# A change to a kernel

A Trainium2 kernel in raw Bass. Each change is traced through the code before it is run; then its result is given, and at the end why.

## The inputs

From the reference program:

~~~python
kernel_name = 'mk_adj_preln_d1_adj_r2_d83e45'
_drawn_inputs = setup_inputs
def setup_inputs(seed: int=0):
    np.random.seed(seed)
    _w = jnp.asarray
    def _rec_inputs():
        import jax
        import jax.numpy as jnp
        _gk = jax.random.key(seed)
        x = -0.0005207 + 1.001 * jax.random.normal(jax.random.fold_in(_gk, 1), (16, 512, 128), jnp.float32)
        _a = jax.random.bernoulli(jax.random.fold_in(_gk, 2), 0.015625, (16, 512, 512))
        _a = jnp.logical_or(_a, jnp.swapaxes(_a, -1, -2))
        _a = jnp.logical_or(_a, jnp.eye(512, dtype=bool))
        _af = _a.astype(jnp.float32)
        _af = _af * jax.random.uniform(jax.random.fold_in(_gk, 3), (16, 512, 512), jnp.float32, 0.05, 1)
        adj = _af
        return (x, adj)
    x, adj = _rec_inputs()
    def _L0_gnn_setup():
        import jax, jax.numpy as jnp
        import numpy as np
        B, N, F = (8, 512, 128)
        OUT, REL = (128, 16)
        NADJ = 7
        key = jax.random.key(seed)
        k0, k1, k2, k3, k4 = jax.random.split(key, 5)
        features = jax.random.normal(k0, (B, N, F), dtype=jnp.float32)
        A1 = jax.random.uniform(k1, (B, N, N), dtype=jnp.float32)
        A2 = jax.random.uniform(k2, (B, N, N), dtype=jnp.float32)
        W = jax.random.normal(k3, (NADJ, F + REL, OUT), dtype=jnp.float32) * 0.05
        W_edges = jnp.ones((NADJ, REL), dtype=jnp.float32)
        b = jax.random.uniform(k4, (N, OUT), dtype=jnp.float32, minval=-0.05, maxval=0.05)
        return {'features': features, 'A1': A1, 'A2': A2, 'W': W, 'W_edges': W_edges, 'b': b}
    _L0_gnn_all = _L0_gnn_setup()
    _L0_gnn_in = {k: v for k, v in _L0_gnn_all.items() if k in ('W', 'W_edges', 'b')}
    del _L0_gnn_all
    return {'x': x, 'adj': adj, 'L0_gnn_W': _L0_gnn_in['W'], 'L0_gnn_W_edges': _L0_gnn_in['W_edges'], 'L0_gnn_b': _L0_gnn_in['b']}
def setup_inputs(seed=0):
    import zlib
    import numpy as np
    out = dict(_drawn_inputs(seed))
    spreads = {'L0_gnn_W_edges': (1.0, 0.2)}
    factors = {'L0_gnn_b': 7.198}
    for name, (base, spread) in spreads.items():
        noise = np.random.default_rng([zlib.crc32(name.encode()), seed]).standard_normal(out[name].shape)
        drawn = base * np.exp(spread * noise) if base else spread * noise
        out[name] = jnp.asarray(drawn.astype(out[name].dtype))
    for name, factor in factors.items():
        out[name] = (out[name] * factor).astype(out[name].dtype)
    return out
~~~

## The kernel

This version passes the check below.

~~~python
from contextlib import ExitStack
import concourse.bass as bass
from concourse import mybir
ALU = mybir.AluOpType
ACT = mybir.ActivationFunctionType
F32 = mybir.dt.float32
F32R = mybir.dt.float32r
EPS = 1e-5
P = 128
H_RELS = (2, 5, 6)
AT_RELS = (3, 4)
A_RELS = (0, 1)
ORDER = H_RELS + AT_RELS + A_RELS
NPROD = len(ORDER)
NPB = 4
ORDER_A = A_RELS + AT_RELS
WARM_UP = 6
GROUP = 32
DVE_CHUNKS = 2
def gnn_kernel(nc: bass.Bass, x: bass.AP, xT: bass.AP, adj: bass.AP, adjT: bass.AP, W: bass.AP,
               W_edgesT: bass.AP, biasT: bass.AP, outT: bass.AP):
    B, N, F = x.shape
    R, FE, O = W.shape
    REL = FE - F
    C = N // P
    assert F == P and O == P and N == C * P and N <= 512 and C * GROUP == P and R == NPROD and B % 2 == 0 and B >= 6
    x_dram = x.rearrange("b (c p) f -> b p c f", p=P)
    adj_dram = adj.rearrange("b (c p) m -> b p c m", p=P)
    adjT_dram = adjT.rearrange("b (c p) n -> b p c n", p=P)
    with ExitStack() as ctx:
        def sb(name, shape, dt=F32):
            return ctx.enter_context(nc.sbuf_tensor(name, shape, dt))
        def pair(name, shape, dt=F32):
            return [sb(f"{name}{i}", shape, dt) for i in range(2)]
        def bank(name):
            return ctx.enter_context(nc.psum_tensor(name, [P, 512], F32))
        def sem(name):
            return ctx.enter_context(nc.semaphore(name))
        x_sb = pair("x_sb", [P, C, F])
        xT_sb = pair("xT_sb", [P, N])
        adj_sb = pair("adj_sb", [P, C, N])
        adjT_sb = pair("adjT_sb", [P, C, N])
        h = pair("h", [P, C, F])
        h_hi = pair("h_hi", [P, C, F], F32R)
        h_lo = pair("h_lo", [P, C, F], F32R)
        hT_hi = pair("hT_hi", [P, N], F32R)
        hT_lo = pair("hT_lo", [P, N], F32R)
        a_hi = pair("a_hi", [P, C, N], F32R)
        a_lo = pair("a_lo", [P, C, N], F32R)
        aT_hi = pair("aT_hi", [P, C, N], F32R)
        aT_lo = pair("aT_lo", [P, C, N], F32R)
        x_bias = pair("x_bias", [P, N])
        sums = pair("sums", [P, 2, C])
        sum_parts = pair("sum_parts", [P, C, GROUP // 4, 2, 2], F32R)
        sumsT = pair("sumsT", [P, N], F32R)
        best = pair("best", [P, N])
        o_sb = pair("o_sb", [P, N])
        stats = sb("stats", [P, C, 6])
        mean_var = sb("mean_var", [P, C, 2])
        var_eps = sb("var_eps", [P, C])
        std = sb("std", [P, C])
        rstd = sb("rstd", [P, C])
        shift = sb("shift", [P, C])
        table_load = sb("table_load", [P, 1])
        wait_carrier = sb("wait_carrier", [P, 1])
        gT_hi = sb("gT_hi", [P, N], F32R)
        gT_lo = sb("gT_lo", [P, N], F32R)
        g_hi = sb("g_hi", [P, N], F32R)
        g_lo = sb("g_lo", [P, N], F32R)
        ident = sb("ident", [P, P])
        ident_r = sb("ident_r", [P, P], F32R)
        w_sb = sb("w_sb", [P, R, O])
        w_hi = sb("w_hi", [P, R, O], F32R)
        w_lo = sb("w_lo", [P, R, O], F32R)
        w_rel = sb("w_rel", [REL, R, O])
        w_edge = sb("w_edge", [REL, R])
        bias_sb = sb("bias_sb", [P, N])
        c_col = sb("c_col", [P, R])
        c_hi = sb("c_hi", [P, R], F32R)
        c_lo = sb("c_lo", [P, R])
        c_parts = sb("c_parts", [P, 4, C, GROUP // 4, 2, 2])
        c_rows = sb("c_rows", [P, 4, O], F32R)
        bank_gT = bank("bank_gT")
        bank_g = bank("bank_g")
        bank_h = bank("bank_h")
        bank_s = bank("bank_s")
        bank_p = [bank(f"bank_p{i}") for i in range(NPB)]
        x_in = [sem(f"x_in{i}") for i in range(2)]
        xT_in = [sem(f"xT_in{i}") for i in range(2)]
        adj_in = [sem(f"adj_in{i}") for i in range(2)]
        adjT_in = [sem(f"adjT_in{i}") for i in range(2)]
        stored = [sem(f"stored{i}") for i in range(2)]
        adj0_in = [sem(f"adj0_in{c}") for c in range(C)]
        wrel_in = sem("wrel_in")
        w_in = sem("w_in")
        bias_in = sem("bias_in")
        ident_zeroed = sem("ident_zeroed")
        ident_ready = sem("ident_ready")
        w_hi_ready = sem("w_hi_ready")
        w_lo_ready = sem("w_lo_ready")
        c_psum = sem("c_psum")
        c_step = sem("c_step")
        crow_psum = sem("crow_psum")
        crow_ready = sem("crow_ready")
        stats_done = sem("stats_done")
        aggr_done = sem("aggr_done")
        vareps_ready = sem("vareps_ready")
        std_ready = sem("std_ready")
        rstd_ready = sem("rstd_ready")
        shift_ready = sem("shift_ready")
        h_ready = sem("h_ready")
        identr_ready = sem("identr_ready")
        h0hi_ready = sem("h0hi_ready")
        hhi_ready = sem("hhi_ready")
        hlo_ready = sem("hlo_ready")
        xb_ready = sem("xb_ready")
        ahi_ready = sem("ahi_ready")
        alo_dve = sem("alo_dve")
        alo_ready = sem("alo_ready")
        aThi_ready = sem("aThi_ready")
        aTlo_pool = sem("aTlo_pool")
        aTlo_dve = sem("aTlo_dve")
        hT_psum = sem("hT_psum")
        hThi_ready = sem("hThi_ready")
        hTlo_ready = sem("hTlo_ready")
        sumhi_ready = sem("sumhi_ready")
        sumlo_ready = sem("sumlo_ready")
        sumsT_psum = sem("sumsT_psum")
        sumsT_ready = sem("sumsT_ready")
        gT_psum = sem("gT_psum")
        gThi_ready = sem("gThi_ready")
        gTlo_ready = sem("gTlo_ready")
        g_psum = sem("g_psum")
        ghi_ready = sem("ghi_ready")
        glo_ready = sem("glo_ready")
        prod_psum = sem("prod_psum")
        best_begun = sem("best_begun")
        best_done = sem("best_done")
        out_ready = sem("out_ready")
        last_out_ready = sem("last_out_ready")
        NBEST = NPROD - 1
        POOL_CHUNKS = C - DVE_CHUNKS
        FIRST, LAST = 2, B - 2
        def landed(b, q, skipped=0):
            return (b - q) * 8 + 16 * (1 - skipped)
        def pipeline(engine_type, step):
            for b in range(1, FIRST):
                step(b, b % 2, False)
            with nc.Fori(FIRST // 2, LAST // 2, engines=[engine_type], hint_back_edge=True) as two:
                for q in range(2):
                    step(two * 2 + q, q, False)
            for b in range(LAST, B):
                step(b, b % 2, b == B - 1)
        block = ctx.enter_context(nc.Block())
        @block.sync
        def _(sp):
            def load(b, q):
                sp.wait_ge(h_ready, b - 1)
                sp.dma_start(x_sb[q][:, :, :], x_dram[b]).then_inc(x_in[q], 16)
                sp.wait_ge(alo_ready, (b - 1) * C - 1)
                sp.wait_ge(alo_dve, 1)
                sp.dma_start(adj_sb[q][:, :, :], adj_dram[b]).then_inc(adj_in[q], 16)
                sp.wait_ge(aTlo_pool, (b - 1) * POOL_CHUNKS)
                sp.wait_ge(aTlo_dve, (b - 1) * DVE_CHUNKS)
                sp.dma_start(adjT_sb[q][:, :, :], adjT_dram[b]).then_inc(adjT_in[q], 16)
                sp.wait_ge(xb_ready, b - 1)
                sp.dma_start(xT_sb[q][:, :], xT[b]).then_inc(xT_in[q], 16)
            def store(b, q):
                sp.wait_ge(out_ready, b + 1)
                sp.dma_start(outT[b], o_sb[q][:, :]).then_inc(stored[q], 16)
            def step(b, q, last):
                if not (isinstance(b, int) and b + 2 >= B):
                    load(b + 2, q)
                store(b - 1, 1 - q)
            sp.dma_start(x_sb[0][:, :, :], x_dram[0]).then_inc(x_in[0], 16)
            sp.dma_start(w_edge[:, :], W_edgesT).then_inc(wrel_in, 16)
            sp.dma_start(w_rel[:, :, :], W[:, F:, :].rearrange("r d o -> d r o")).then_inc(wrel_in, 16)
            for c in range(C):
                sp.dma_start(adj_sb[0][:, c, :], adj_dram[0][:, c, :]).then_inc(adj0_in[c], 16)
            sp.dma_start(w_sb[:, :, :], W[:, :F, :].rearrange("r f o -> f r o")).then_inc(w_in, 16)
            sp.dma_start(adjT_sb[0][:, :, :], adjT_dram[0]).then_inc(adjT_in[0], 16)
            sp.dma_start(x_sb[1][:, :, :], x_dram[1]).then_inc(x_in[1], 16)
            sp.dma_start(adj_sb[1][:, :, :], adj_dram[1]).then_inc(adj_in[1], 16)
            sp.dma_start(adjT_sb[1][:, :, :], adjT_dram[1]).then_inc(adjT_in[1], 16)
            sp.dma_start(bias_sb[:, :], biasT).then_inc(bias_in, 16)
            sp.dma_start(xT_sb[0][:, :], xT[0]).then_inc(xT_in[0], 16)
            sp.dma_start(xT_sb[1][:, :], xT[1]).then_inc(xT_in[1], 16)
            load(2, 0)
            pipeline(mybir.EngineType.SP, step)
            sp.wait_ge(last_out_ready, 1)
            sp.dma_start(outT[B - 1], o_sb[(B - 1) % 2][:, :]).then_inc(stored[(B - 1) % 2], 16)
            for q in range(2):
                sp.wait_ge(stored[q], 16 * (B // 2))
        @block.gpsimd
        def _(pool):
            def split_adj_lo(b, q, again):
                if again:
                    pool.wait_ge(gT_psum, b - 1)
                for c in range(C if again or b > 0 else C - 1):
                    pool.wait_ge(ahi_ready, b * C + c + 1)
                    nc.gpsimd.tensor_tensor(a_lo[q][:, c, :], adj_sb[q][:, c, :], a_hi[q][:, c, :].bitcast(F32),
                                            ALU.subtract).then_inc(alo_ready, 1)
            def split_adjT_lo(b, q, again):
                if again:
                    pool.wait_ge(g_psum, b - 1)
                for c in range(DVE_CHUNKS, C):
                    pool.wait_ge(aThi_ready, b * C + c + 1)
                    nc.gpsimd.tensor_tensor(aT_lo[q][:, c, :], adjT_sb[q][:, c, :], aT_hi[q][:, c, :].bitcast(F32),
                                            ALU.subtract).then_inc(aTlo_pool, 1)
            def add_bias(b, q, again):
                pool.wait_ge(xT_in[q], landed(b, q))
                if again:
                    pool.wait_ge(out_ready, b - 1)
                nc.gpsimd.tensor_tensor(x_bias[q][:, :], xT_sb[q][:, :], bias_sb[:, :], ALU.add).then_inc(xb_ready, 1)
            def finish(b, q, again):
                pool.wait_ge(xb_ready, b + 1)
                if again:
                    pool.wait_ge(stored[q], landed(b, q, 1))
                pool.wait_ge(best_done, (b + 1) * NBEST)
                nc.gpsimd.tensor_tensor(o_sb[q][:, :], best[q][:, :], x_bias[q][:, :], ALU.add).then_inc(out_ready, 1)
            def step(b, q, last):
                nb, nq = b + 1, 1 - q
                finish(b - 1, nq, not (isinstance(b, int) and b <= 2))
                if not last:
                    split_adj_lo(nb, nq, True)
                    add_bias(nb, nq, True)
                    split_adjT_lo(nb, nq, True)
            nc.gpsimd.memset(ident[:, :], 0.0).then_inc(ident_zeroed, 1)
            pool.wait_ge(ident_zeroed, 1)
            nc.gpsimd.affine_select(out=ident[:, :], in_=ident[:, :], compare_op=ALU.not_equal, fill=1.0,
                                    base=0, pattern=[[-1, P]], channel_multiplier=1).then_inc(ident_ready, 1)
            split_adj_lo(0, 0, False)
            split_adjT_lo(0, 0, False)
            split_adj_lo(1, 1, False)
            split_adjT_lo(1, 1, False)
            pool.wait_ge(bias_in, 16)
            add_bias(0, 0, False)
            add_bias(1, 1, False)
            pipeline(mybir.EngineType.Pool, step)
        @block.scalar
        def _(act):
            def std_of(b):
                act.wait_ge(vareps_ready, b + 1)
                nc.scalar.activation(std[:, :], var_eps[:, :], ACT.Sqrt).then_inc(std_ready, 1)
            def split_adj(b, q, chunks, again):
                for c in chunks:
                    if isinstance(b, int) and b == 0:
                        act.wait_ge(adj0_in[c], 16)
                    elif c == 0:
                        act.wait_ge(adj_in[q], landed(b, q, 1 - q))
                    if again and c == 0:
                        act.wait_ge(gT_psum, b - 1)
                        act.wait_ge(sumlo_ready, b - 1)
                    nc.scalar.activation(a_hi[q][:, c, :], adj_sb[q][:, c, :], ACT.Copy,
                                         accum_out=sums[q][:, 0, c:c + 1]).then_inc(ahi_ready, 1)
            def split_adjT(b, q, chunks, again):
                for c in chunks:
                    if c == 0:
                        act.wait_ge(adjT_in[q], landed(b, q))
                        if again:
                            act.wait_ge(g_psum, b - 1)
                    nc.scalar.activation(aT_hi[q][:, c, :], adjT_sb[q][:, c, :], ACT.Copy,
                                         accum_out=sums[q][:, 1, c:c + 1]).then_inc(aThi_ready, 1)
            def make_h(b, q, again):
                act.wait_ge(shift_ready, b + 1)
                if again:
                    act.wait_ge(hT_psum, b - 1)
                    act.wait_ge(hlo_ready, b - 1)
                for c in range(C):
                    last = nc.scalar.activation(h[q][:, c, :], x_sb[q][:, c, :], ACT.Relu,
                                                bias=shift[:, c:c + 1], scale=rstd[:, c:c + 1])
                last.then_inc(h_ready, 1)
            def split_h(b, q, again):
                act.wait_ge(h_ready, b + 1)
                if again:
                    act.wait_ge(g_psum, b - 1)
                nc.scalar.activation(h_hi[q][:, :, :], h[q][:, :, :], ACT.Copy).then_inc(hhi_ready, 1)
            def split_hT(b, q, again):
                act.wait_ge(hT_psum, b + 1)
                if again:
                    act.wait_ge(prod_psum, (b - 2) * NPROD + len(H_RELS))
                nc.scalar.activation(hT_hi[q][:, :], bank_h[:, 0:N], ACT.Copy).then_inc(hThi_ready, 1)
            def split_gT(b, first):
                act.wait_ge(gT_psum, b + 1)
                if not first:
                    act.wait_ge(prod_psum, b * NPROD - len(A_RELS))
                nc.scalar.activation(gT_hi[:, :], bank_gT[:, 0:N], ACT.Copy).then_inc(gThi_ready, 1)
            def split_g(b, first):
                act.wait_ge(g_psum, b + 1)
                if not first:
                    act.wait_ge(prod_psum, b * NPROD)
                nc.scalar.activation(g_hi[:, :], bank_g[:, 0:N], ACT.Copy).then_inc(ghi_ready, 1)
            def begin_best(b, q, again):
                r = ORDER[0]
                act.wait_ge(prod_psum, b * NPROD + 1)
                if again:
                    act.wait_ge(out_ready, b - 1)
                nc.scalar.activation(best[q][:, :], bank_p[0][:, 0:N], ACT.Identity,
                                     bias=c_col[:, r:r + 1]).then_inc(best_begun, 1)
            def copy_sumsT(b, q, again):
                act.wait_ge(sumsT_psum, b + 1)
                if again:
                    act.wait_ge(prod_psum, (b - 1) * NPROD)
                for c in range(C):
                    rows = slice(c * GROUP, (c + 1) * GROUP)
                    last = nc.scalar.activation(sumsT[q][rows, c * P:(c + 1) * P], bank_s[rows, 0:P], ACT.Copy)
                last.then_inc(sumsT_ready, 1)
            def step(b, q, last):
                nb, nq = b + 1, 1 - q
                if not last:
                    split_adj(nb, nq, range(C), True)
                    split_adjT(nb, nq, range(0, 2), True)
                    std_of(nb)
                split_gT(b, False)
                copy_sumsT(b, q, not (isinstance(b, int) and b < 2))
                begin_best(b, q, not (isinstance(b, int) and b < 2))
                if not last:
                    make_h(nb, nq, True)
                    split_h(nb, nq, True)
                    split_adjT(nb, nq, range(2, 3), True)
                split_g(b, False)
                if not last:
                    split_hT(nb, nq, True)
                    split_adjT(nb, nq, range(3, C), True)
            act.wait_ge(ident_ready, 1)
            nc.scalar.activation(table_load[:, :], ident[:, 0:1], ACT.Sqrt)
            split_adj(0, 0, range(0, 1), False)
            std_of(0)
            make_h(0, 0, False)
            split_adj(0, 0, range(1, C), False)
            split_hT(0, 0, False)
            act.wait_ge(w_in, 16)
            nc.scalar.activation(w_hi[:, :, :], w_sb[:, :, :], ACT.Copy).then_inc(w_hi_ready, 1)
            split_adjT(0, 0, range(C), False)
            split_gT(0, True)
            std_of(1)
            act.wait_ge(c_step, 1)
            begin_best(0, 0, False)
            make_h(1, 1, False)
            split_adj(1, 1, range(0, 1), False)
            split_h(1, 1, False)
            copy_sumsT(0, 0, False)
            split_g(0, True)
            split_adj(1, 1, range(1, C), False)
            split_adjT(1, 1, range(0, 1), False)
            split_hT(1, 1, False)
            split_adjT(1, 1, range(1, C), False)
            pipeline(mybir.EngineType.Activation, step)
        @block.vector
        def _(dve):
            def variance(b, q):
                dve.wait_ge(x_in[q], landed(b, q))
                for c in range(C):
                    last = nc.vector.bn_stats(stats[:, c, :], x_sb[q][:, c, :])
                last.then_inc(stats_done, 1)
                dve.wait_ge(stats_done, b + 1)
                nc.vector.memset(wait_carrier[:, :], 0.0)
                for c in range(C):
                    last = nc.vector.bn_aggr(mean_var[:, c, :], stats[:, c, :])
                last.then_inc(aggr_done, 1)
                dve.wait_ge(aggr_done, b + 1)
                nc.vector.tensor_scalar(var_eps[:, :], mean_var[:, :, 1], EPS, None, ALU.add).then_inc(vareps_ready, 1)
            def scale_and_shift(b, first):
                dve.wait_ge(std_ready, b + 1)
                if not first:
                    dve.wait_ge(h_ready, b)
                nc.vector.reciprocal(rstd[:, :], std[:, :]).then_inc(rstd_ready, 1)
                dve.wait_ge(rstd_ready, b + 1)
                nc.vector.scalar_tensor_tensor(out=shift[:, :], in0=mean_var[:, :, 0], scalar=-1.0, in1=rstd[:, :],
                                               op0=ALU.mult, op1=ALU.mult).then_inc(shift_ready, 1)
            def split_h_lo(b, q):
                dve.wait_ge(hhi_ready, b)
                nc.vector.tensor_tensor(h_lo[q][:, :, :], h[q][:, :, :], h_hi[q][:, :, :].bitcast(F32),
                                        ALU.subtract).then_inc(hlo_ready, 1)
            def split_hT_lo(b, q):
                dve.wait_ge(hThi_ready, b + 1)
                nc.vector.tensor_tensor(hT_lo[q][:, :], bank_h[:, 0:N], hT_hi[q][:, :].bitcast(F32),
                                        ALU.subtract).then_inc(hTlo_ready, 1)
            def split_adjT_lo(b, q):
                for c in range(DVE_CHUNKS):
                    dve.wait_ge(aThi_ready, b * C + c + 1)
                    nc.vector.tensor_tensor(aT_lo[q][:, c, :], adjT_sb[q][:, c, :], aT_hi[q][:, c, :].bitcast(F32),
                                            ALU.subtract).then_inc(aTlo_dve, 1)
            def split_gT_lo(b):
                dve.wait_ge(gThi_ready, b + 1)
                nc.vector.tensor_tensor(gT_lo[:, :], bank_gT[:, 0:N], gT_hi[:, :].bitcast(F32),
                                        ALU.subtract).then_inc(gTlo_ready, 1)
            def split_g_lo(b):
                dve.wait_ge(ghi_ready, b + 1)
                nc.vector.tensor_tensor(g_lo[:, :], bank_g[:, 0:N], g_hi[:, :].bitcast(F32),
                                        ALU.subtract).then_inc(glo_ready, 1)
            def split_sums(b, q, again):
                dve.wait_ge(ahi_ready, (b + 1) * C)
                dve.wait_ge(aThi_ready, (b + 1) * C)
                if again:
                    dve.wait_ge(sumsT_psum, b - 1)
                parts = sum_parts[q]
                s = sums[q][:, :, :].rearrange("p d c -> p c d")
                for copy in range(2):
                    last = nc.vector.tensor_copy(parts[:, :, copy, :, 0], s)
                last.then_inc(sumhi_ready, 1)
                dve.wait_ge(sumhi_ready, b + 1)
                for copy in range(2):
                    last = nc.vector.tensor_tensor(parts[:, :, copy, :, 1], s, parts[:, :, copy, :, 0].bitcast(F32),
                                                   ALU.subtract)
                last.then_inc(sumlo_ready, 1)
            def take_best(b, q, i):
                r = ORDER[i]
                if i == 1:
                    dve.wait_ge(best_begun, b + 1)
                else:
                    dve.wait_ge(best_done, b * NBEST + i - 1)
                dve.wait_ge(prod_psum, b * NPROD + i + 1)
                if r in H_RELS:
                    op = nc.vector.scalar_tensor_tensor(out=best[q][:, :], in0=bank_p[i % NPB][:, 0:N],
                                                        scalar=c_col[:, r:r + 1], in1=best[q][:, :],
                                                        op0=ALU.add, op1=ALU.max)
                else:
                    op = nc.vector.tensor_tensor(best[q][:, :], bank_p[i % NPB][:, 0:N], best[q][:, :], ALU.max)
                op.then_inc(best_done, 1)
            def step(b, q, last):
                nb, nq = b + 1, 1 - q
                if not last:
                    variance(nb, nq)
                    split_adjT_lo(nb, nq)
                    scale_and_shift(nb, False)
                split_gT_lo(b)
                take_best(b, q, 1)
                take_best(b, q, 2)
                if not last:
                    split_h_lo(nb, nq)
                split_g_lo(b)
                take_best(b, q, 3)
                if not last:
                    split_hT_lo(nb, nq)
                take_best(b, q, 4)
                take_best(b, q, 5)
                if not last:
                    split_sums(nb, nq, True)
                take_best(b, q, 6)
            dve.wait_ge(ident_ready, 1)
            nc.vector.tensor_copy(ident_r[:, :], ident[:, :]).then_inc(identr_ready, 1)
            nc.vector.memset(c_parts[:, :, :, :, :, :], 0.0)
            variance(0, 0)
            scale_and_shift(0, True)
            for q in range(2):
                nc.vector.memset(sum_parts[q][:, :, :, :, :].bitcast(F32), 0.0)
                nc.vector.memset(sumsT[q][:, :].bitcast(F32), 0.0)
            dve.wait_ge(c_psum, 1)
            nc.vector.tensor_copy(c_col[:, :], bank_g[:, 0:R]).then_inc(c_step, 1)
            dve.wait_ge(c_step, 1)
            nc.vector.tensor_copy(c_hi[:, :], c_col[:, :]).then_inc(c_step, 1)
            dve.wait_ge(h_ready, 1)
            nc.vector.tensor_copy(h_hi[0][:, :, :], h[0][:, :, :]).then_inc(h0hi_ready, 1)
            dve.wait_ge(h0hi_ready, 1)
            nc.vector.tensor_tensor(h_lo[0][:, :, :], h[0][:, :, :], h_hi[0][:, :, :].bitcast(F32),
                                    ALU.subtract).then_inc(hlo_ready, 1)
            dve.wait_ge(ahi_ready, C)
            nc.vector.tensor_tensor(a_lo[0][:, C - 1, :], adj_sb[0][:, C - 1, :], a_hi[0][:, C - 1, :].bitcast(F32),
                                    ALU.subtract).then_inc(alo_dve, 1)
            dve.wait_ge(c_step, 2)
            nc.vector.tensor_tensor(c_lo[:, :], c_col[:, :], c_hi[:, :].bitcast(F32), ALU.subtract).then_inc(c_step, 1)
            dve.wait_ge(c_step, 3)
            for d, rels in enumerate((A_RELS, AT_RELS)):
                for copy, part in enumerate((c_hi[:, :].bitcast(F32), c_lo[:, :])):
                    for s in range(2):
                        last = nc.vector.tensor_copy(
                            c_parts[:, 2 * d:2 * d + 2, :, copy, d, s],
                            part[:, rels[0]:rels[0] + 2].unsqueeze(2).to_broadcast([P, 2, C]))
            last.then_inc(c_step, 1)
            split_hT_lo(0, 0)
            dve.wait_ge(w_hi_ready, 1)
            nc.vector.tensor_tensor(w_lo[:, :, :], w_sb[:, :, :], w_hi[:, :, :].bitcast(F32),
                                    ALU.subtract).then_inc(w_lo_ready, 1)
            variance(1, 1)
            split_gT_lo(0)
            dve.wait_ge(crow_psum, 1)
            nc.vector.tensor_copy(c_rows[:, :, :], bank_p[NPB - 1][:, :].rearrange("k (r o) -> k r o", r=4)
                                  ).then_inc(crow_ready, 1)
            scale_and_shift(1, False)
            split_adjT_lo(0, 0)
            split_sums(0, 0, False)
            take_best(0, 0, 1)
            take_best(0, 0, 2)
            split_h_lo(1, 1)
            split_g_lo(0)
            take_best(0, 0, 3)
            take_best(0, 0, 4)
            split_hT_lo(1, 1)
            split_adjT_lo(1, 1)
            take_best(0, 0, 5)
            split_sums(1, 1, False)
            take_best(0, 0, 6)
            pipeline(mybir.EngineType.DVE, step)
            dve.wait_ge(xb_ready, B)
            dve.wait_ge(stored[(B - 1) % 2], landed(B - 1, (B - 1) % 2, 1))
            dve.wait_ge(best_done, B * NBEST)
            nc.vector.tensor_tensor(o_sb[(B - 1) % 2][:, :], best[(B - 1) % 2][:, :], x_bias[(B - 1) % 2][:, :],
                                    ALU.add).then_inc(last_out_ready, 1)
        @block.tensor
        def _(pe):
            def transpose_h(b, q, first):
                pe.wait_ge(h_ready, b + 1)
                if not first:
                    pe.wait_ge(hTlo_ready, b)
                for c in range(C):
                    last = nc.tensor.transpose(bank_h[:, c * P:(c + 1) * P], h[q][:, c, :], ident[:, :])
                last.then_inc(hT_psum, 1)
            def transpose_sums(b, q, first):
                if not first:
                    pe.wait_ge(sumsT_ready, b)
                pe.wait_ge(sumlo_ready, b + 1)
                nc.tensor.matmul(bank_s[:, 0:P], sum_parts[q][:, :, :, :, :].rearrange("p e a b c -> p (e a b c)"),
                                 ident_r[:, :], start=True, stop=True).then_inc(sumsT_psum, 1)
            def aggregate_T(b, q, first):
                pe.wait_ge(hlo_ready, b + 1)
                if not first:
                    pe.wait_ge(gTlo_ready, b)
                for c in range(C):
                    pe.wait_ge(ahi_ready, b * C + c + 1)
                    nc.tensor.matmul(bank_gT[:, 0:N], h_hi[q][:, c, :], a_hi[q][:, c, :], start=(c == 0), stop=False)
                    nc.tensor.matmul(bank_gT[:, 0:N], h_lo[q][:, c, :], a_hi[q][:, c, :], start=False, stop=False)
                for c in range(C):
                    if not first:
                        pe.wait_ge(alo_ready, b * C + c)
                    elif c < C - 1:
                        pe.wait_ge(alo_ready, c + 1)
                    else:
                        pe.wait_ge(alo_dve, 1)
                    last = nc.tensor.matmul(bank_gT[:, 0:N], h_hi[q][:, c, :], a_lo[q][:, c, :],
                                            start=False, stop=(c == C - 1))
                last.then_inc(gT_psum, 1)
            def aggregate(b, q, first):
                if not first:
                    pe.wait_ge(glo_ready, b)
                for c in range(C):
                    pe.wait_ge(aThi_ready, b * C + c + 1)
                    nc.tensor.matmul(bank_g[:, 0:N], h_hi[q][:, c, :], aT_hi[q][:, c, :], start=(c == 0), stop=False)
                    nc.tensor.matmul(bank_g[:, 0:N], h_lo[q][:, c, :], aT_hi[q][:, c, :], start=False, stop=False)
                for c in range(C):
                    if c < DVE_CHUNKS:
                        pe.wait_ge(aTlo_dve, b * DVE_CHUNKS + c + 1)
                    else:
                        pe.wait_ge(aTlo_pool, b * POOL_CHUNKS + c - DVE_CHUNKS + 1)
                    last = nc.tensor.matmul(bank_g[:, 0:N], h_hi[q][:, c, :], aT_lo[q][:, c, :],
                                            start=False, stop=(c == C - 1))
                last.then_inc(g_psum, 1)
            def product(b, q, i, first):
                r = ORDER[i]
                dst = bank_p[i % NPB][:, 0:N]
                if i == NPB:
                    pe.wait_ge(best_begun, b + 1)
                elif i > NPB:
                    pe.wait_ge(best_done, b * NBEST + i - NPB)
                elif not first:
                    pe.wait_ge(best_done, b * NBEST)
                if r in H_RELS:
                    pe.wait_ge(hTlo_ready, b + 1)
                    hi, lo = hT_hi[q], hT_lo[q]
                elif r in AT_RELS:
                    pe.wait_ge(gTlo_ready, b + 1)
                    hi, lo = gT_hi, gT_lo
                else:
                    pe.wait_ge(glo_ready, b + 1)
                    hi, lo = g_hi, g_lo
                nc.tensor.matmul(dst, w_hi[:, r, :], hi[:, :], start=True, stop=False)
                nc.tensor.matmul(dst, w_lo[:, r, :], hi[:, :], start=False, stop=False)
                last = nc.tensor.matmul(dst, w_hi[:, r, :], lo[:, :], start=False, stop=(r in H_RELS))
                if r not in H_RELS:
                    pe.wait_ge(sumsT_ready, b + 1)
                    last = nc.tensor.matmul(dst, c_rows[:, ORDER_A.index(r), :], sumsT[q][:, :],
                                            start=False, stop=True)
                last.then_inc(prod_psum, 1)
            def step(b, q, last):
                nb, nq = b + 1, 1 - q
                aggregate_T(b, q, False)
                transpose_sums(b, q, False)
                for i in range(3):
                    product(b, q, i, False)
                aggregate(b, q, False)
                if not last:
                    transpose_h(nb, nq, False)
                for i in range(3, NPROD):
                    product(b, q, i, False)
            pe.wait_ge(ident_ready, 1)
            for _ in range(WARM_UP):
                nc.tensor.matmul(bank_p[0][:, 0:P], ident[:, :], ident[:, :], start=True, stop=True)
            pe.wait_ge(wrel_in, 32)
            for r in range(R):
                last = nc.tensor.matmul(bank_g[:, r:r + 1], w_rel[:, r, :], w_edge[:, r:r + 1], start=True, stop=True)
            last.then_inc(c_psum, 1)
            for _ in range(2):
                nc.tensor.matmul(bank_p[0][:, 0:P], ident[:, :], ident[:, :], start=True, stop=True)
            transpose_h(0, 0, True)
            for _ in range(1):
                nc.tensor.matmul(bank_p[0][:, 0:P], ident[:, :], ident[:, :], start=True, stop=True)
            aggregate_T(0, 0, True)
            pe.wait_ge(c_step, 4)
            for k in range(4):
                turn = nc.tensor.transpose(bank_p[NPB - 1][:, k * P:(k + 1) * P],
                                           c_parts[:, k, :, :, :, :].rearrange("p e a b c -> p (e a b c)"),
                                           ident[:, :])
            turn.then_inc(crow_psum, 1)
            pe.wait_ge(w_lo_ready, 1)
            for i in range(3):
                product(0, 0, i, True)
            aggregate(0, 0, True)
            pe.wait_ge(identr_ready, 1)
            transpose_sums(0, 0, True)
            transpose_h(1, 1, False)
            pe.wait_ge(crow_ready, 1)
            for i in range(3, NPROD):
                product(0, 0, i, True)
            pipeline(mybir.EngineType.PE, step)
def kernel(x, adj, L0_gnn_W, L0_gnn_W_edges, L0_gnn_b):
    import numpy as np
    import concourse.bacc as bacc
    from concourse.bass_utils import run_bass_kernel_spmd
    batch, nodes, features = x.shape
    given = {
        "x": np.ascontiguousarray(x),
        "xT": np.ascontiguousarray(np.transpose(x, (0, 2, 1))),
        "adj": np.ascontiguousarray(adj),
        "adjT": np.ascontiguousarray(np.transpose(adj, (0, 2, 1))),
        "W": np.ascontiguousarray(L0_gnn_W),
        "W_edgesT": np.ascontiguousarray(np.transpose(L0_gnn_W_edges)),
        "biasT": np.ascontiguousarray(np.transpose(L0_gnn_b)),
    }
    nc = bacc.Bacc("TRN2", target_bir_lowering=False, num_devices=1)
    arrays, args = {}, []
    for name, a in given.items():
        arrays[f"in_{name}_dram"] = a
        args.append(nc.dram_tensor(f"in_{name}_dram", a.shape, mybir.dt.from_np(a.dtype), kind="ExternalInput").ap())
    args.append(nc.dram_tensor("out_0_dram", (batch, features, nodes), F32, kind="ExternalOutput").ap())
    gnn_kernel(nc, *args)
    r = run_bass_kernel_spmd(nc, [arrays], core_ids=[0])
    return np.ascontiguousarray(np.transpose(r.results[0]["out_0_dram"], (0, 2, 1)))
~~~

## The check

Each version is built for the chip and then run in the instruction-level simulator with its race detector on. The run must end, and the outputs must be finite and agree with the reference within bounds. A version can fail by a data race, a semaphore race, a deadlock, NaN or inf, wrong values, a read of memory that it has not written, or a refusal by the build. The simulator fills memory that was never written with NaN and refuses most reads of bytes that still belong to an earlier tile.

## Change 1, to the kernel above

~~~diff
--- before.py
+++ after.py
@@ -85,19 +85,24 @@
         bank_h = bank("bank_h")
         bank_s = bank("bank_s")
         bank_p = [bank(f"bank_p{i}") for i in range(NPB)]
+        x0_in = [sem(f"x0_in{i}") for i in range(2)]
         x_in = [sem(f"x_in{i}") for i in range(2)]
         xT_in = [sem(f"xT_in{i}") for i in range(2)]
         adj_in = [sem(f"adj_in{i}") for i in range(2)]
         adjT_in = [sem(f"adjT_in{i}") for i in range(2)]
         stored = [sem(f"stored{i}") for i in range(2)]
         adj0_in = [sem(f"adj0_in{c}") for c in range(C)]
+        adjT0_in = [sem(f"adjT0_in{c}") for c in range(C)]
         wrel_in = sem("wrel_in")
-        w_in = sem("w_in")
+        wh_in = sem("wh_in")
+        wa_in = sem("wa_in")
         bias_in = sem("bias_in")
         ident_zeroed = sem("ident_zeroed")
         ident_ready = sem("ident_ready")
+        parts_zeroed = sem("parts_zeroed")
         w_hi_ready = sem("w_hi_ready")
-        w_lo_ready = sem("w_lo_ready")
+        wh_lo_ready = sem("wh_lo_ready")
+        wa_lo_ready = sem("wa_lo_ready")
         c_psum = sem("c_psum")
         c_step = sem("c_step")
         crow_psum = sem("crow_psum")
@@ -110,6 +115,8 @@
         shift_ready = sem("shift_ready")
         h_ready = sem("h_ready")
         identr_ready = sem("identr_ready")
+        h0_scaled = sem("h0_scaled")
+        h0_ready = sem("h0_ready")
         h0hi_ready = sem("h0hi_ready")
         hhi_ready = sem("hhi_ready")
         hlo_ready = sem("hlo_ready")
@@ -139,6 +146,8 @@
         out_ready = sem("out_ready")
         last_out_ready = sem("last_out_ready")
         NBEST = NPROD - 1
+        NH = len(H_RELS)
+        HALF = C // 2
         POOL_CHUNKS = C - DVE_CHUNKS
         FIRST, LAST = 2, B - 2
         def landed(b, q, skipped=0):
@@ -156,6 +165,7 @@
         def _(sp):
             def load(b, q):
                 sp.wait_ge(h_ready, b - 1)
+                sp.wait_ge(h0_scaled, 1)
                 sp.dma_start(x_sb[q][:, :, :], x_dram[b]).then_inc(x_in[q], 16)
                 sp.wait_ge(alo_ready, (b - 1) * C - 1)
                 sp.wait_ge(alo_dve, 1)
@@ -172,13 +182,20 @@
                 if not (isinstance(b, int) and b + 2 >= B):
                     load(b + 2, q)
                 store(b - 1, 1 - q)
-            sp.dma_start(x_sb[0][:, :, :], x_dram[0]).then_inc(x_in[0], 16)
+            for i in range(2):
+                half = slice(i * C // 2, (i + 1) * C // 2)
+                sp.dma_start(x_sb[0][:, half, :], x_dram[0][:, half, :]).then_inc(x0_in[i], 16)
             sp.dma_start(w_edge[:, :], W_edgesT).then_inc(wrel_in, 16)
             sp.dma_start(w_rel[:, :, :], W[:, F:, :].rearrange("r d o -> d r o")).then_inc(wrel_in, 16)
             for c in range(C):
                 sp.dma_start(adj_sb[0][:, c, :], adj_dram[0][:, c, :]).then_inc(adj0_in[c], 16)
-            sp.dma_start(w_sb[:, :, :], W[:, :F, :].rearrange("r f o -> f r o")).then_inc(w_in, 16)
-            sp.dma_start(adjT_sb[0][:, :, :], adjT_dram[0]).then_inc(adjT_in[0], 16)
+            w_dram = W[:, :F, :].rearrange("r f o -> f r o")
+            sp.dma_start(w_sb[:, 0:1, :], w_dram[:, 2:3, :]).then_inc(wh_in, 16)
+            sp.dma_start(w_sb[:, 1:3, :], w_dram[:, 5:7, :]).then_inc(wh_in, 16)
+            for c in range(C):
+                sp.dma_start(adjT_sb[0][:, c, :], adjT_dram[0][:, c, :]).then_inc(adjT0_in[c], 16)
+            sp.dma_start(w_sb[:, 3:5, :], w_dram[:, 3:5, :]).then_inc(wa_in, 16)
+            sp.dma_start(w_sb[:, 5:7, :], w_dram[:, 0:2, :]).then_inc(wa_in, 16)
             sp.dma_start(x_sb[1][:, :, :], x_dram[1]).then_inc(x_in[1], 16)
             sp.dma_start(adj_sb[1][:, :, :], adj_dram[1]).then_inc(adj_in[1], 16)
             sp.dma_start(adjT_sb[1][:, :, :], adjT_dram[1]).then_inc(adjT_in[1], 16)
@@ -229,8 +246,15 @@
             pool.wait_ge(ident_zeroed, 1)
             nc.gpsimd.affine_select(out=ident[:, :], in_=ident[:, :], compare_op=ALU.not_equal, fill=1.0,
                                     base=0, pattern=[[-1, P]], channel_multiplier=1).then_inc(ident_ready, 1)
+            for q in range(2):
+                nc.gpsimd.memset(sum_parts[q][:, :, :, :, :].bitcast(F32), 0.0)
+                last = nc.gpsimd.memset(sumsT[q][:, :].bitcast(F32), 0.0)
+            last.then_inc(parts_zeroed, 1)
             split_adj_lo(0, 0, False)
             split_adjT_lo(0, 0, False)
+            pool.wait_ge(w_hi_ready, 2)
+            nc.gpsimd.tensor_tensor(w_lo[:, NH:, :], w_sb[:, NH:, :], w_hi[:, NH:, :].bitcast(F32),
+                                    ALU.subtract).then_inc(wa_lo_ready, 1)
             split_adj_lo(1, 1, False)
             split_adjT_lo(1, 1, False)
             pool.wait_ge(bias_in, 16)
@@ -255,8 +279,10 @@
                                          accum_out=sums[q][:, 0, c:c + 1]).then_inc(ahi_ready, 1)
             def split_adjT(b, q, chunks, again):
                 for c in chunks:
-                    if c == 0:
-                        act.wait_ge(adjT_in[q], landed(b, q))
+                    if isinstance(b, int) and b == 0:
+                        act.wait_ge(adjT0_in[c], 16)
+                    elif c == 0:
+                        act.wait_ge(adjT_in[q], landed(b, q, 1 - q))
                         if again:
                             act.wait_ge(g_psum, b - 1)
                     nc.scalar.activation(aT_hi[q][:, c, :], adjT_sb[q][:, c, :], ACT.Copy,
@@ -317,41 +343,52 @@
                 if not last:
                     make_h(nb, nq, True)
                     split_h(nb, nq, True)
+                split_g(b, False)
+                if not last:
                     split_adjT(nb, nq, range(2, 3), True)
-                split_g(b, False)
-                if not last:
                     split_hT(nb, nq, True)
                     split_adjT(nb, nq, range(3, C), True)
             act.wait_ge(ident_ready, 1)
             nc.scalar.activation(table_load[:, :], ident[:, 0:1], ACT.Sqrt)
+            std_of(0)
             split_adj(0, 0, range(0, 1), False)
-            std_of(0)
-            make_h(0, 0, False)
+            act.wait_ge(shift_ready, 1)
+            for c in range(HALF):
+                last = nc.scalar.activation(h[0][:, c, :], x_sb[0][:, c, :], ACT.Relu,
+                                            bias=shift[:, c:c + 1], scale=rstd[:, c:c + 1])
+            last.then_inc(h_ready, 1)
             split_adj(0, 0, range(1, C), False)
             split_hT(0, 0, False)
-            act.wait_ge(w_in, 16)
-            nc.scalar.activation(w_hi[:, :, :], w_sb[:, :, :], ACT.Copy).then_inc(w_hi_ready, 1)
+            act.wait_ge(wh_in, 32)
+            nc.scalar.activation(w_hi[:, :NH, :], w_sb[:, :NH, :], ACT.Copy).then_inc(w_hi_ready, 1)
             split_adjT(0, 0, range(C), False)
             split_gT(0, True)
+            act.wait_ge(wa_in, 32)
+            nc.scalar.activation(w_hi[:, NH:, :], w_sb[:, NH:, :], ACT.Copy).then_inc(w_hi_ready, 1)
             std_of(1)
             act.wait_ge(c_step, 1)
             begin_best(0, 0, False)
             make_h(1, 1, False)
+            split_h(1, 1, False)
             split_adj(1, 1, range(0, 1), False)
-            split_h(1, 1, False)
             copy_sumsT(0, 0, False)
             split_g(0, True)
             split_adj(1, 1, range(1, C), False)
-            split_adjT(1, 1, range(0, 1), False)
             split_hT(1, 1, False)
-            split_adjT(1, 1, range(1, C), False)
+            split_adjT(1, 1, range(C), False)
             pipeline(mybir.EngineType.Activation, step)
         @block.vector
         def _(dve):
             def variance(b, q):
-                dve.wait_ge(x_in[q], landed(b, q))
-                for c in range(C):
-                    last = nc.vector.bn_stats(stats[:, c, :], x_sb[q][:, c, :])
+                if isinstance(b, int) and b == 0:
+                    for c in range(C):
+                        if c % HALF == 0:
+                            dve.wait_ge(x0_in[c // HALF], 16)
+                        last = nc.vector.bn_stats(stats[:, c, :], x_sb[0][:, c, :])
+                else:
+                    dve.wait_ge(x_in[q], landed(b, q, 1 - q))
+                    for c in range(C):
+                        last = nc.vector.bn_stats(stats[:, c, :], x_sb[q][:, c, :])
                 last.then_inc(stats_done, 1)
                 dve.wait_ge(stats_done, b + 1)
                 nc.vector.memset(wait_carrier[:, :], 0.0)
@@ -443,23 +480,33 @@
             nc.vector.memset(c_parts[:, :, :, :, :, :], 0.0)
             variance(0, 0)
             scale_and_shift(0, True)
-            for q in range(2):
-                nc.vector.memset(sum_parts[q][:, :, :, :, :].bitcast(F32), 0.0)
-                nc.vector.memset(sumsT[q][:, :].bitcast(F32), 0.0)
+            dve.wait_ge(shift_ready, 1)
+            for c in range(HALF, C):
+                last = nc.vector.tensor_scalar(h[0][:, c, :], x_sb[0][:, c, :], rstd[:, c:c + 1], shift[:, c:c + 1],
+                                               ALU.mult, ALU.add)
+            last.then_inc(h0_scaled, 1)
+            dve.wait_ge(h0_scaled, 1)
+            nc.vector.tensor_scalar(h[0][:, HALF:, :], h[0][:, HALF:, :], 0.0, None, ALU.max).then_inc(h0_ready, 1)
+            dve.wait_ge(h_ready, 1)
+            nc.vector.tensor_copy(h_hi[0][:, :HALF, :], h[0][:, :HALF, :])
+            dve.wait_ge(h0_ready, 1)
+            nc.vector.tensor_copy(h_hi[0][:, HALF:, :], h[0][:, HALF:, :]).then_inc(h0hi_ready, 1)
+            dve.wait_ge(h0hi_ready, 1)
+            nc.vector.tensor_tensor(h_lo[0][:, :, :], h[0][:, :, :], h_hi[0][:, :, :].bitcast(F32),
+                                    ALU.subtract).then_inc(hlo_ready, 1)
             dve.wait_ge(c_psum, 1)
             nc.vector.tensor_copy(c_col[:, :], bank_g[:, 0:R]).then_inc(c_step, 1)
             dve.wait_ge(c_step, 1)
             nc.vector.tensor_copy(c_hi[:, :], c_col[:, :]).then_inc(c_step, 1)
-            dve.wait_ge(h_ready, 1)
-            nc.vector.tensor_copy(h_hi[0][:, :, :], h[0][:, :, :]).then_inc(h0hi_ready, 1)
-            dve.wait_ge(h0hi_ready, 1)
-            nc.vector.tensor_tensor(h_lo[0][:, :, :], h[0][:, :, :], h_hi[0][:, :, :].bitcast(F32),
-                                    ALU.subtract).then_inc(hlo_ready, 1)
+            dve.wait_ge(c_step, 2)
+            nc.vector.tensor_tensor(c_lo[:, :], c_col[:, :], c_hi[:, :].bitcast(F32), ALU.subtract).then_inc(c_step, 1)
             dve.wait_ge(ahi_ready, C)
             nc.vector.tensor_tensor(a_lo[0][:, C - 1, :], adj_sb[0][:, C - 1, :], a_hi[0][:, C - 1, :].bitcast(F32),
                                     ALU.subtract).then_inc(alo_dve, 1)
-            dve.wait_ge(c_step, 2)
-            nc.vector.tensor_tensor(c_lo[:, :], c_col[:, :], c_hi[:, :].bitcast(F32), ALU.subtract).then_inc(c_step, 1)
+            split_hT_lo(0, 0)
+            dve.wait_ge(w_hi_ready, 1)
+            nc.vector.tensor_tensor(w_lo[:, :NH, :], w_sb[:, :NH, :], w_hi[:, :NH, :].bitcast(F32),
+                                    ALU.subtract).then_inc(wh_lo_ready, 1)
             dve.wait_ge(c_step, 3)
             for d, rels in enumerate((A_RELS, AT_RELS)):
                 for copy, part in enumerate((c_hi[:, :].bitcast(F32), c_lo[:, :])):
@@ -468,25 +515,22 @@
                             c_parts[:, 2 * d:2 * d + 2, :, copy, d, s],
                             part[:, rels[0]:rels[0] + 2].unsqueeze(2).to_broadcast([P, 2, C]))
             last.then_inc(c_step, 1)
-            split_hT_lo(0, 0)
-            dve.wait_ge(w_hi_ready, 1)
-            nc.vector.tensor_tensor(w_lo[:, :, :], w_sb[:, :, :], w_hi[:, :, :].bitcast(F32),
-                                    ALU.subtract).then_inc(w_lo_ready, 1)
+            split_adjT_lo(0, 0)
+            split_gT_lo(0)
             variance(1, 1)
-            split_gT_lo(0)
+            scale_and_shift(1, False)
             dve.wait_ge(crow_psum, 1)
             nc.vector.tensor_copy(c_rows[:, :, :], bank_p[NPB - 1][:, :].rearrange("k (r o) -> k r o", r=4)
                                   ).then_inc(crow_ready, 1)
-            scale_and_shift(1, False)
-            split_adjT_lo(0, 0)
+            dve.wait_ge(parts_zeroed, 1)
             split_sums(0, 0, False)
             take_best(0, 0, 1)
             take_best(0, 0, 2)
             split_h_lo(1, 1)
             split_g_lo(0)
             take_best(0, 0, 3)
+            split_hT_lo(1, 1)
             take_best(0, 0, 4)
-            split_hT_lo(1, 1)
             split_adjT_lo(1, 1)
             take_best(0, 0, 5)
             split_sums(1, 1, False)
@@ -501,7 +545,9 @@
         def _(pe):
             def transpose_h(b, q, first):
                 pe.wait_ge(h_ready, b + 1)
-                if not first:
+                if first:
+                    pe.wait_ge(h0_ready, 1)
+                else:
                     pe.wait_ge(hTlo_ready, b)
                 for c in range(C):
                     last = nc.tensor.transpose(bank_h[:, c * P:(c + 1) * P], h[q][:, c, :], ident[:, :])
@@ -563,9 +609,9 @@
                 else:
                     pe.wait_ge(glo_ready, b + 1)
                     hi, lo = g_hi, g_lo
-                nc.tensor.matmul(dst, w_hi[:, r, :], hi[:, :], start=True, stop=False)
-                nc.tensor.matmul(dst, w_lo[:, r, :], hi[:, :], start=False, stop=False)
-                last = nc.tensor.matmul(dst, w_hi[:, r, :], lo[:, :], start=False, stop=(r in H_RELS))
+                nc.tensor.matmul(dst, w_hi[:, i, :], hi[:, :], start=True, stop=False)
+                nc.tensor.matmul(dst, w_lo[:, i, :], hi[:, :], start=False, stop=False)
+                last = nc.tensor.matmul(dst, w_hi[:, i, :], lo[:, :], start=False, stop=(r in H_RELS))
                 if r not in H_RELS:
                     pe.wait_ge(sumsT_ready, b + 1)
                     last = nc.tensor.matmul(dst, c_rows[:, ORDER_A.index(r), :], sumsT[q][:, :],
@@ -595,21 +641,22 @@
             for _ in range(1):
                 nc.tensor.matmul(bank_p[0][:, 0:P], ident[:, :], ident[:, :], start=True, stop=True)
             aggregate_T(0, 0, True)
+            pe.wait_ge(wh_lo_ready, 1)
+            for i in range(NH):
+                product(0, 0, i, True)
             pe.wait_ge(c_step, 4)
             for k in range(4):
                 turn = nc.tensor.transpose(bank_p[NPB - 1][:, k * P:(k + 1) * P],
                                            c_parts[:, k, :, :, :, :].rearrange("p e a b c -> p (e a b c)"),
                                            ident[:, :])
             turn.then_inc(crow_psum, 1)
-            pe.wait_ge(w_lo_ready, 1)
-            for i in range(3):
-                product(0, 0, i, True)
             aggregate(0, 0, True)
             pe.wait_ge(identr_ready, 1)
             transpose_sums(0, 0, True)
             transpose_h(1, 1, False)
+            pe.wait_ge(wa_lo_ready, 1)
             pe.wait_ge(crow_ready, 1)
-            for i in range(3, NPROD):
+            for i in range(NH, NPROD):
                 product(0, 0, i, True)
             pipeline(mybir.EngineType.PE, step)
 def kernel(x, adj, L0_gnn_W, L0_gnn_W_edges, L0_gnn_b):
~~~

### Trace

1. The diff, hunk by hunk.
 - Semaphores: adds `x0_in[2]`, `adjT0_in[4]`, `wh_in`/`wa_in` for `w_in`, `parts_zeroed`, `wh_lo_ready`/`wa_lo_ready` for `w_lo_ready`, `h0_scaled`, `h0_ready`; constants NH=3, HALF=2.
 - SP: a `h0_scaled` wait in `load`; `x_sb[0]` arrives in halves, `w_sb` in four pieces in a new order, `adjT_sb[0]` in chunks.
 - Pool: zeroes `sum_parts`/`sumsT`; makes `w_lo[:, NH:]`.
 - ACT: `split_adjT` waits; `split_g` before chunk 2 of `split_adjT`; prologue reordered; half of `h[0]`; `w_hi` in two parts.
 - DVE: `variance` waits, the other half of `h[0]`, prologue reordered, `w_lo[:, :NH]`.
 - PE: `h0_ready` wait, weights indexed by `i`, products 0-2 before the `c_parts` transposes, `wa_lo_ready` wait.

2. Semaphore counts after the removed first DMAs. `x_in[0]` and `adjT_in[0]` now get their first 16 from `load(2, 0)`. `landed(b, q, 1 - q)` gives 16 for b=2, q=0, 32 for b=4; for q=1 it gives 16 for b=1, 32 for b=3. Both match. Batch 0 takes `x0_in[c // HALF]` at c=0 and 2, and `adjT0_in[c]`. In `split_adjT`, `if again` now sits under `elif c == 0`; `again` is never true for b=0, so the `g_psum` guard remains for b≥2. About 61 semaphores grow by 11.

3. Weight layout. Slot 0 holds W[2], slots 1-2 W[5:7], slots 3-4 W[3:5], slots 5-6 W[0:2]: relations 2,5,6,3,4,0,1, exactly `ORDER`. `w_hi[:, i, :]` is therefore right. `c_col[:, r]`, `w_rel` and `w_edge` keep index r and their loading is unchanged. `c_rows` keeps `ORDER_A.index(r)`.

4. Weight readiness. `act.wait_ge(wh_in, 32)` needs both DMAs complete, as 32 is the total. `w_hi_ready` reaches 1 for slots 0-2 and 2 for slots 3-6. DVE waits 1, Pool waits 2; PE waits `wh_lo_ready` before products 0-2 and `wa_lo_ready` before products 3-6. The lo writer waited for hi, so hi is covered as well.

5. Is `h[0]` built without a race? ACT writes chunks 0-1 after `shift_ready` 1, which follows `rstd_ready` and both bn_stats. DVE itself waits `shift_ready` 1 before its `tensor_scalar` on chunks 2-3. The Trainium skill warns that VectorE read-after-write without a semaphore is stale; the in-place max is preceded by `dve.wait_ge(h0_scaled, 1)`, the copy by `h0_ready`, the subtraction by `h0hi_ready`. The first-half copy waits `h_ready` 1; it carries no increment, but the next copy on the strict-FIFO VectorE carries `h0hi_ready`. Two pointer scalars are both fp32 [P,1], with one start partition for all operands. Multiply, add, then max with 0 equals Relu up to rounding.

6. Who else reads or overwrites these? `transpose_h(0)` waits `h_ready` 1 and `h0_ready` 1. `aggregate_T(0)` waits `hlo_ready` 1. Reload of `x_sb[0]` waits `h_ready` 1 (ACT half) and `h0_scaled` 1 (DVE half, bn_stats earlier). `make_h(2)` waits `hT_psum` 1 and `hlo_ready` 1. `scale_and_shift(1, False)` overwrites `rstd`/`shift` after `h_ready` 1; DVE's own readers were already waited for through `h0_scaled`.

7. Moved zeroing. Pool writes four memsets, with the increment on the last. Each Q7 core serves its partitions in order, so the last memset's join of eight cores implies each core's earlier shares. DVE waits `parts_zeroed` before `split_sums(0)`. ACT's first `sumsT[0]` write waits `sumsT_psum`, which follows `sumlo_ready`, hence the zeroing; `sumsT[1]` comes later on the same chain. Memset is a Pool operation into SBUF, so the operand is legal.

8. PSUM banks. `bank_g` holds `c_col`'s source until DVE copies it; `aggregate(0)` still comes after `pe.wait_ge(c_step, 4)`. Products 0-2 use banks 0-2, while the transposes use `bank_p[3]`; product 3 follows `crow_ready`. Product 4 waits `best_begun`, products 5 and 6 wait `best_done` 1 and 2. `transpose_h(1)` waits `hTlo_ready` 1. In `c_parts`, the memset is separated from the copies by many waited DVE operations.

9. Prologue deadlock?
 - PE needs `wrel_in`, then both halves of h, produced by DVE before its `c_psum` wait. PE's c matmuls precede `transpose_h`, so no cycle.
 - DVE then does the c steps, waits `ahi_ready` 4 (ACT, no PE need), makes `alo_dve`, then waits `hThi_ready` (transpose done), then `w_hi_ready` 1, which ACT issues straight after `split_hT`.
 - PE finishes `aggregate_T(0)` with Pool's `alo_ready` 3. ACT goes through `split_adjT(0)`, `split_gT(0)`, second `w_hi`, `std_of(1)`; the last needs DVE `variance(1)`, which comes after only `split_gT_lo`.
 - DVE waits `crow_psum`: PE needs `wh_lo_ready` and `c_step` 4, both earlier on DVE.
 - `make_h(1)` and `split_h(1)` precede `split_h_lo(1)`. `split_g_lo(0)` needs `copy_sumsT(0)` and `aggregate(0)`, whose Pool lo chunks come before Pool's `w_hi_ready` wait.
 - DVE's `split_hT_lo(1, 1)` now comes before `take_best` 4: it needs ACT's `split_hT(1)`, which needs only `transpose_h(1)`. PE product 6 needs `best_done` 2, already given. No cycle.

10. Pool's wait on `w_hi_ready` 2 delays `split_adj_lo(1)`, but ACT reaches that `w_hi` without batch 1's lo parts. SP `load(3)` waits `alo_ready` 7 = 3 + 4, which Pool reaches.

11. Steady step, b=2: ACT's `split_g(2)` waits `g_psum` 3. PE `aggregate(2)` uses lo parts of batch 2 made in the previous step and needs nothing from chunk 2 of batch 3. DVE's `split_adjT_lo(3)` needs only chunks 0-1, split first. Pool's chunks 2-3 simply run later. The final step skips the nb parts and keeps `split_g`. The middle trips have the same order.

12. WAR on the chunked batch 0 buffers: `adjT_sb[0]` reload waits `aTlo_pool` 2 and `aTlo_dve` 2, each following ACT's read. `adj_sb[0]` waits are unchanged. `std`, `var_eps` and `mean_var` reuse stays behind `vareps_ready`, `std_ready` and `stats_done`.

13. Every suspicion closed. The riskiest new access is the reload of `x_sb[0]` while two engines consume its halves, closed by `sp.wait_ge(h0_scaled, 1)` beside the `h_ready` wait; next is the shared h build, closed by `h0_ready`. The forecast is that the check is met.

Verdict before the run: it passes the check (chance of passing: 91 in 100).

### Result

The version passed the check.

## Why change 1 passed

A near version failed with a data race:

~~~text
RaceCondition: Single-core race (core 0)
WRITE(x_sb0) without proper synchronization with prior op READ(x_sb0) which is DVE instruction #15, but this WRITE is only synchronized with DVE instructions through #14. The current op is SDMA packets on HWDGE queue of SP (qSPDynamicHW) engines 0,1,2,3,4,5,6,7,8,9,10,11,12,13,14,15 (#22 on engine 0).
[cut]
~~~

From that version to this one:

~~~diff
--- before.py
+++ after.py
@@ -166,4 +166,5 @@
             def load(b, q):
                 sp.wait_ge(h_ready, b - 1)
+                sp.wait_ge(h0_scaled, 1)
                 sp.dma_start(x_sb[q][:, :, :], x_dram[b]).then_inc(x_in[q], 16)
                 sp.wait_ge(alo_ready, (b - 1) * C - 1)
~~~

The easiest place to break is the reload of `x_sb[0]` by `load(2, 0)`. In the earlier passing kernel ACT's `make_h(0, 0, False)` read all four chunks of `x_sb[0]`, so `sp.wait_ge(h_ready, b - 1)`, there h_ready ≥ 1, covered every late reader. Now ACT's increment covers chunks 0 and 1 only. DVE reads chunks 2 and 3 in two `tensor_scalar` instructions, ordered for SP only by the increment of `h0_scaled`. `sp.wait_ge(h0_scaled, 1)` keeps the load behind both.

The near version differs by exactly that line. Counting DVE compute instructions from 1, 1 is the `ident_r` copy, 2 the `c_parts` memset, 3 to 6 `bn_stats`, 7 the carrier memset, 8 to 11 `bn_aggr`, 12 `var_eps`, 13 the reciprocal, 14 `shift`, 15 the chunk 2 `tensor_scalar`. The message says the write is synchronized through #14, which is what h_ready 1 implies through ACT's `shift_ready` wait, and blames the read #15.

The rule comes from the code and the message: a semaphore orders only what its incrementer finished or waited for. The Trainium skill agrees that engines run independently. The simulator pass does not settle the chip.

The trace in hindsight. The forecast was right. Step 6 decided it: the reload waits for `h_ready` 1 for the ACT half and `h0_scaled` 1 for the DVE half, and step 13 named this as the riskiest access.

Step 5 says "both bn_stats"; `variance(0, 0)` issues four, one per chunk, in two halves. Step 9 says `variance(1)` "comes after only split_gT_lo"; `split_adjT_lo(0, 0)` stands before that as well. It needs `aThi_ready` 2, which ACT gives before `split_gT(0, True)`, so no cycle arises. Step 9 also has both halves of h "produced by DVE"; ACT produces chunks 0 and 1 (`h_ready`) and DVE only chunks 2 and 3 (`h0_ready`). ACT's half needs nothing from PE, so the conclusion stands.

The run settles, in the simulator, the doubts on deadlock in the reordered prologue, the weight layout and the zeroing moved to Pool.

To carry over. When part of a buffer's reading moves from one engine to another, check that the wait before the buffer's reload also covers the new reader; the old semaphore vouches only for the engine that still increments it and what that engine waited for.
